# A change to a kernel

A Trainium2 kernel in Tile. Each change is traced through the code before it is run; then its result is given, and at the end why.

## The inputs

From the reference program:

~~~python
kernel_name = 'mk_hybrid_d2_jaxref_r8_2f08df'
~~~

The reference program's inputs, by name, type and shape:

~~~text
L0_attn_a_hidden_states: float32 [1, 1024, 256]
L0_attn_a_Wq: float32 [256, 256]
L0_attn_a_bq: float32 [256]
L0_attn_a_Wk: float32 [256, 256]
L0_attn_a_bk: float32 [256]
L0_attn_a_Wv: float32 [256, 256]
L0_attn_a_bv: float32 [256]
L0_attn_a_Wo: float32 [256, 256]
L0_attn_a_bo: float32 [256]
L0_attn_a_truth_gate: float32 [1]
L0_attn_a_balance_gate: float32 [1]
L0_attn_a_order_gate: float32 [1]
L0_attn_a_justice_gate: float32 [1]
L0_attn_a_harmony_gate: float32 [1]
L0_attn_b_Wq: float32 [256, 192]
L0_attn_b_Wk: float32 [256, 192]
L0_attn_b_Wv: float32 [256, 384]
L0_attn_b_Wa: float32 [256, 6]
L0_attn_b_Wb: float32 [256, 6]
L0_attn_b_Wg: float32 [256, 384]
L0_attn_b_Wo: float32 [384, 256]
L0_attn_b_conv_wq: float32 [192, 4]
L0_attn_b_conv_wk: float32 [192, 4]
L0_attn_b_conv_wv: float32 [384, 4]
L0_attn_b_A_log: float32 [6]
L0_attn_b_dt_bias: float32 [6]
L0_attn_b_norm_weight: float32 [64]
L0_ffn_W_up: float32 [1024, 256]
L0_ffn_W_gate: float32 [1024, 256]
L0_ffn_W_down: float32 [256, 1024]
L1_attn_a_key: float32 [2, 256, 256]
L1_attn_a_value: float32 [2, 256, 256]
L1_attn_a_Wqkv: float32 [768, 256]
L1_attn_a_Wproj: float32 [256, 256]
L1_attn_a_bproj: float32 [256]
L1_attn_b_Wqd: float32 [256, 64]
L1_attn_b_Wqu: float32 [64, 256]
L1_attn_b_Wqr: float32 [64, 1024]
L1_attn_b_Wkvd: float32 [256, 64]
L1_attn_b_Wku: float32 [64, 256]
L1_attn_b_Wvu: float32 [64, 256]
L1_attn_b_Wkr: float32 [256, 64]
L1_attn_b_Wo: float32 [256, 256]
L1_ffn_gate_w: float32 [8, 256]
L1_ffn_w_up: float32 [704, 256]
L1_ffn_w_gate: float32 [704, 256]
L1_ffn_w_down: float32 [256, 704]
L1_ffn_up_A: float32 [8, 16, 256]
L1_ffn_up_B: float32 [8, 704, 16]
L1_ffn_gate_A: float32 [8, 16, 256]
L1_ffn_gate_B: float32 [8, 704, 16]
L1_ffn_down_A: float32 [8, 16, 704]
L1_ffn_down_B: float32 [8, 256, 16]
~~~

## The kernel

This version passes the check below. Parts that the changes do not touch are left out, as marked.

~~~python
from collections import deque
from contextlib import ExitStack
from functools import partial
import numpy as np
import concourse.bacc as bacc
import concourse.bass as bass
import concourse.tile as tile
from concourse import bass_isa, mybir
from concourse._compat import with_exitstack
from concourse.bass_utils import run_bass_kernel_spmd
F32 = mybir.dt.float32
AF = mybir.ActivationFunctionType
ALU = mybir.AluOpType
AX = mybir.AxisListType
PSUM = bass.MemoryType.PSUM
P = 128
S = 1024
D = 256
NT = S // P
KC = D // P
HALF = 512
NH = 16
RD, NOPE = 64, 16
DQK = RD + NOPE
DH, DK, DV = 6, 32, 64
FF = 1024
# ... lines 27 to 35 stand in the diff
    pe, dve, act, pool = nc.tensor, nc.vector, nc.scalar, nc.gpsimd
    const = ctx.enter_context(tc.tile_pool(name="const", bufs=1))
    xpool = ctx.enter_context(tc.tile_pool(name="x", bufs=1))
    def load(p, name, src, shape, eng=None):
        t = p.tile(shape, F32, tag=name, name=name)
        (eng or nc.sync).dma_start(out=t, in_=src)
        return t
    def rows(ap):
        return ap.rearrange("(k p) n -> p k n", p=P)
    def everywhere(p, name, n):
        return load(p, name, w[name].partition_broadcast(P), [P, n])
    copies = [0]
    def evacuate(dst, src):
        copies[0] += 1
        if copies[0] % 2:
            dve.tensor_copy(dst, src)
        else:
            act.copy(dst, src)
    x = xpool.tile([P, NT, D], F32, tag="x", name="x")
    for i in range(NT):
        nc.sync.dma_start(out=x[:, i, :], in_=w["x"][i * P : (i + 1) * P, :])
    sq = load(const, "squares", w["squares"].rearrange("n p m -> p n m"), [P, SPREAD + 4, P])
    ident = sq[:, IDENT, :]
    ones = const.tile([P, P], F32, tag="ones", name="ones")
# ... lines 60 to 63 left out
    norms = ctx.enter_context(tc.tile_pool(name="ln", bufs=2))
    HT = HALF // P
    class Norm:
        def __init__(self):
            self.xT = xpool.tile([P, KC, S], F32, tag="xT", name="xT", bufs=2)
            self.left = [self.steps(hf) for hf in range(2)]
        def steps(self, hf):
            tiles = range(hf * HT, (hf + 1) * HT)
            mv = norms.tile([P, HT, 2], F32, tag="mv", name="mv")
            for n, i in enumerate(tiles):
                st = norms.tile([P, 6], F32, tag="st", name="st")
# ... lines 75 to 81 left out
            for n, i in enumerate(tiles):
                xn = norms.tile([P, D], F32, tag="xn", name="xn")
                dve.tensor_scalar(xn, x[:, i, :], mv[:, n, 0:1], rstd[:, n : n + 1], ALU.subtract, ALU.mult)
                pt = self.bank()[:, : KC * P].rearrange("p (k n) -> p k n", k=KC)
# ... lines 86 to 89 left out
        def step(self, hf, bank):
            self.bank = bank
            if self.left[hf] is not None and next(self.left[hf], self) is self:
                self.left[hf] = None
            return self.left[hf] is not None
        def need(self, hf, bank):
            while self.step(hf, bank):
                pass
    def mm(ps, pairs):
        for n, (a, b) in enumerate(pairs):
            pe.matmul(ps, lhsT=a, rhs=b, start=(n == 0), stop=(n == len(pairs) - 1))
    def project_T(pp, tag, wt, c0, n, srcs, use, bufs=2):
        for hf in range(2):
            ps = pp.tile([P, HALF], F32, tag=tag, name=tag, bufs=bufs)
            mm(
                ps[:n],
                [(wt[:, k, c0 : c0 + n], srcs[:, k, hf * HALF : (hf + 1) * HALF]) for k in range(KC)],
            )
            use(slice(hf * HALF, (hf + 1) * HALF), ps[:n])
    GH = 4
# ... lines 110 to 113 left out
        for u, (g, hf) in enumerate(UNITS):
# ... lines 115 to 122 left out
        maxima, weights, sums, turned = {}, {}, {}, {}
        O = {}
        chores = deque()
        def bank(name="ln"):
            return pp.tile([P, HALF], F32, tag="st", name=name, bufs=3)
# ... lines 128 to 223 left out
            raw = ap.tile([P, HALF], F32, tag="raw", name="raw", bufs=1)
# ... lines 225 to 303 left out
    def values(pp, V, i, pairs, bias=None):
        ps = pp.tile([P, HALF], F32, tag="st", name="pv", bufs=3)[:, :D]
        mm(ps, pairs)
        src = ps.rearrange("p (h d) -> p h d", d=16)
        if bias is None:
            evacuate(V[:, i, :, :16], src)
        else:
            dve.tensor_tensor(V[:, i, :, :16], src, bias.rearrange("p (h d) -> p h d", d=16), ALU.add)
# ... lines 312 to 314 left out
        ps = bank("po")[:, :D]
# ... lines 316 to 319 left out
        xT = norm.xT
# ... lines 321 to 324 left out
        def bank(name="ln"):
            return pp.tile([P, HALF], F32, tag="st", name=name, bufs=3)
# ... lines 327 to 350 left out
    def attn_a(wt, norm, after):
        with (
            tc.tile_pool(name="a1", bufs=1) as a1,
            tc.tile_pool(name="a2", bufs=2) as a2,
            tc.tile_pool(name="a_ps", bufs=2, space=PSUM) as pp,
# ... lines 356 to 374 left out
    def attn_c(wt, norm, after):
        with (
            tc.tile_pool(name="c1", bufs=1) as a1,
            tc.tile_pool(name="c2", bufs=2) as a2,
            tc.tile_pool(name="c_ps", bufs=2, space=PSUM, reuse_waits="tile") as pp,
# ... lines 380 to 386 left out
    def attn_d(wt, wo, free, norm, after):
        xT = norm.xT
        scale = float(DQK) ** -0.5
        with (
            tc.tile_pool(name="d1", bufs=1) as a1,
            tc.tile_pool(name="d_ps", bufs=2, space=PSUM, reuse_waits="tile") as pp,
        ):
            for hf in range(2):
                norm.need(hf, lambda: pp.tile([P, HALF], F32, tag="st", name="ln", bufs=3))
# ... lines 396 to 399 left out
            V = a1.tile([P, NT, NH, 32], F32, tag="V", name="V")
            blank_values(V)
            latents = ExitStack()
            a2 = latents.enter_context(tc.tile_pool(name="d2", bufs=2))
# ... lines 404 to 408 left out
                by = a2.tile([P, HALF], F32, tag="by", name="by")
# ... lines 410 to 418 left out
            def beside(out_a, out_b, wn, c0, a, b, cols):
                for r, dst, src in ((0, out_a, a), (RD, out_b, b)):
                    pe.matmul(
                        dst, lhsT=wt[wn][r : r + RD, c0 : c0 + P], rhs=src[r : r + RD, cols], start=True, stop=True
# ... lines 423 to 440 left out
            with tc.tile_pool(name="d3", bufs=2) as a2:
# ... lines 442 to 447 left out
        dve.tensor_reduce(part, wt, AX.X, ALU.add, apply_absolute_value=True)
# ... lines 449 to 458 left out
    def ffn(wt, norm, after):
        xT = norm.xT
        with (
            tc.tile_pool(name="f2", bufs=2, reuse_waits="tile") as f2,
            tc.tile_pool(name="f_ps", bufs=2, space=PSUM, reuse_waits="tile") as pp,
        ):
            def bank():
                return pp.tile([P, HALF], F32, tag="po", name="ln")
            norm.need(0, bank)
            for hf in range(2):
                cols = slice(hf * HALF, (hf + 1) * HALF)
                hT = f2.tile([P, FF // P, HALF], F32, tag="hT", name="hT")
                for e in range(FF // P):
                    pu = pp.tile([P, HALF], F32, tag="pu", name="pu")
                    pg = pp.tile([P, HALF], F32, tag="pg", name="pg")
                    for ps, wn in ((pu, "f_wu"), (pg, "f_wg")):
                        mm(ps, [(wt[wn][:, k, e * P : (e + 1) * P], xT[:, k, cols]) for k in range(KC)])
                    sl = f2.tile([P, HALF], F32, tag="sl", name="sl")
                    act.activation(sl, pu, AF.Silu)
                    dve.tensor_tensor(hT[:, e, :], sl, pg, ALU.mult)
                    if e >= 1:
                        (after if hf else norm).step(1 - hf, bank)
                for t in range(HALF // P):
                    i = hf * (HALF // P) + t
                    po = bank()[:, :D]
                    mm(po, [(hT[:, e, t * P : (t + 1) * P], wt["f_wd"][:, e, :]) for e in range(FF // P)])
                    dve.tensor_tensor(x[:, i, :], x[:, i, :], po, ALU.add)
# ... lines 486 to 744 stand in the diff
            tc.tile_pool(name="m1", bufs=1, reuse_waits="tile") as m1,
            tc.tile_pool(name="m2", bufs=2, reuse_waits="tile") as m2,
            tc.tile_pool(name="m_ps", bufs=3, space=PSUM, reuse_waits="tile") as pp,
        ):
            def bank(tag, name):
                return pp.tile([P, HALF], F32, tag=tag, name=name, bufs=2 if tag == "py" else 3)
            for hf in range(2):
                norm.need(hf, lambda: bank("py", "ln"))
            pairs = [(hf, e) for hf in range(2) for e in range(HIDC)]
            banks, z, hs, ld, tops_of = {}, {}, {}, {}, {}
            def part(n):
                hf, e = pairs[n]
                rows_ = min(P, HID - e * P)
                return hf, slice(hf * HALF, (hf + 1) * HALF), e, rows_, slice(e * P, e * P + rows_)
            def base(n):
                if n in banks or n >= len(pairs):
                    return
                hf, cols, e, r, es = part(n)
                banks[n] = bank("pu", "pu"), bank("pg", "pg")
                for ps, wn in zip(banks[n], ("m_up", "m_gate_w")):
                    for k in range(KC):
                        pe.matmul(ps[:r], lhsT=wt[wn][:, k, es], rhs=xT[:, k, cols], start=(k == 0), stop=False)
            masks = [m1.tile([P, S], F32, tag=f"mask{n}", name=f"mask{n}") for n in range(5)]
            pl = bank("py", "pl")[:, : NT * EXP].rearrange("p (c e) -> p c e", e=EXP)
# ... lines 769 to 772 left out
            with tc.tile_pool(name="m3", bufs=1) as m3:
                lg = m3.tile([P, NT, EXP], F32, tag="lg", name="lg")
                dve.tensor_copy(lg, pl)
                shape = [P, NT, EXP]
# ... lines 777 to 779 left out
                first = m3.tile([P, NT], F32, tag="first", name="first")
# ... lines 781 to 793 left out
                sums = m3.tile([P, 2], F32, tag="sums", name="sums")
# ... lines 795 to 798 left out
                pt = bank("py", "pt2")[:, :2]
# ... lines 800 to 808 left out
                for c in range(0, NT, 4):
                    pt = bank("py", "ptm")[: 4 * EXP]
# ... lines 811 to 832 left out
                    hs[hf] = m2.tile([P, HIDC, HALF], F32, tag="hs", name="hs")
# ... lines 834 to 859 left out
            def down(hf):
                for t in range(HALF // P):
                    i = hf * (HALF // P) + t
                    ts = slice(t * P, (t + 1) * P)
                    po = bank(("pu", "pg")[t % 2], "po")[:, :D]
# ... lines 865 to 902 left out
    def load_c(p):
        t = {n: load(p, n, rows(w[n]), [P, w[n].shape[0] // P, w[n].shape[1]]) for n in ("c_wq", "c_wk", "c_wv", "c_wo")}
        t["c_bo"] = everywhere(p, "c_bo", D)
        return t
    def load_d(p):
        t = {n: load(p, n, rows(w[n]), [P, w[n].shape[0] // P, w[n].shape[1]]) for n in ("d_wqd", "d_wkvd", "d_wkr")}
        for n in ("d_wqr", "d_wn", "d_wvu", "cos", "sin"):
            t[n] = load(p, n, w[n], list(w[n].shape))
        return t
    def load_m(p):
        t = {
            n: load(p, n, rows(w[n]), [P, w[n].shape[0] // P, w[n].shape[1]], pool)
            for n in ("m_gate", "m_up", "m_gate_w", "m_down", "m_up_A", "m_gate_A", "m_down_A")
        }
        for n in ("m_up_B", "m_gate_B", "m_down_B", "m_order", "m_spread"):
            t[n] = load(p, n, w[n], list(w[n].shape), pool)
        return t
    def load_f(p):
        t = {}
        with (
            tc.tile_pool(name="f_raw", bufs=2) as rp,
            tc.tile_pool(name="f_tot", bufs=1, space=PSUM) as pp,
        ):
            for n in ("f_wu", "f_wg", "f_wd"):
                k, m = w[n].shape[0] // P, w[n].shape[1]
                raw = rp.tile([P, k, m], F32, tag="raw", name="raw")
                nc.sync.dma_start(out=raw, in_=rows(w[n]))
# ... lines 930 to 937 stand in the diff
            wa = load_a(pa)
            wf = load_f(w0)
            wb = load_b(w0)
            n_f = Norm()
            attn_a(wa, n_a, n_f)
        n_b = Norm()
# ... lines 944 to 949 stand in the diff
        wm = load_m(w1)
        wo = load(w1, "d_wo", rows(w["d_wo"]), [P, NH // GH, D])
        n_m = Norm()
        attn_c(wc, n_c, n_m)
        right.close()
        wd = load_d(right.enter_context(tc.tile_pool(name="w_d", bufs=1, side="right")))
        n_d = Norm()
        moe(wm, n_m, n_d)
        n_m = Norm()
        attn_d(wd, wo, right.close, n_d, n_m)
        moe(wm, n_m, None)
    for i in range(NT):
# ... lines 962 to 971 stand in the diff
    cos, sin = np.tile(np.cos(ang), (1, 2)).T, np.tile(np.sin(ang), (1, 2)).T
    sin = np.concatenate([-sin[: RD // 2], sin[RD // 2 :]])
    kind, expert, rank = np.arange(4 * EXP)[:, None] // EXP, np.arange(4 * EXP)[:, None] % EXP, c // RANK
    one, two = ((kind == j) & (expert == rank) for j in range(2))
    every = rank == rank
    spread = [one, two, 1.0 * two - one, (kind == 2) & every, (kind == 3) & every]
    c32 = {
        "m_spread": np.stack([np.asarray(s, np.float32) for s in spread], 1),
        "squares": np.stack([np.asarray(s, np.float32) for s in squares]),
        "cos": np.tile(cos, (2, 1)),
        "sin": np.tile(sin, (2, 1)),
        "extra": (np.arange(P) % 32 == 16)[:, None],
        "m_order": np.tile(np.arange(EXP, 0, -1), (P, 1)),
    }
    return {k: np.ascontiguousarray(v, dtype=np.float32) for k, v in c32.items()}
def _layouts(i):
    i = {k: np.asarray(v) for k, v in i.items()}
    def pad_heads(wt):
        return np.pad(wt.reshape(-1, NH, 16), ((0, 0), (0, 0), (0, 16))).reshape(-1, NH * 32)
    a, b, c, d, m = "L0_attn_a_", "L0_attn_b_", "L1_attn_a_", "L1_attn_b_", "L1_ffn_"
    w = {"x": i[a + "hidden_states"].reshape(S, D)}
    for n in "qk":
        w["a_w" + n] = pad_heads(i[a + "W" + n].T)
        w["a_b" + n] = pad_heads(i[a + "b" + n][None]).reshape(4, P).T
# ... lines 996 to 1005 left out
    cq, ck, cv = (qkv[:, n].reshape(NH * 16, D).T for n in range(3))
# ... lines 1007 to 1041 left out
~~~

## The check

Each version is built for the chip and then run in the instruction-level simulator with its race detector on. The run must end, and the outputs must be finite and agree with the reference within bounds. A version can fail by a data race, a semaphore race, a deadlock, NaN or inf, wrong values, a read of memory that it has not written, or a refusal by the build. The simulator fills memory that was never written with NaN and refuses most reads of bytes that still belong to an earlier tile. Tile gives a tile its slot at its first write; tiles of one tag take their slots in the order in which the code first writes them, while other ready work may be reordered; a deadlock over slots is found when the kernel is built. The race detector takes semaphore waits and drains, with what follows from them, as order. Queue order serves between TensorE's matmuls and transposes, except in the row-tile case below; on another engine it does not order a compute instruction's write after an earlier compute instruction's read, whatever the distance. It also counts as data races, when nothing orders them, two engines on one PSUM bank and 32-partition quadrant, reads included; two matmuls from different row tiles of one tiling mode into one bank and quadrant; and two Pool instructions in which different Q7 cores both read or both write the same 16 partitions, the cores being counted from each operand's start partition. A wait on an engine's compute instruction covers its earlier compute instructions. Most reads of SBUF or PSUM bytes last written under another tensor's name are refused, padding included.

## Change 1, to the kernel above

~~~diff
--- before.py
+++ after.py
@@ -27,9 +27,7 @@
 HID, EXP, RANK = 704, 8, 16
 HIDC = 6
 NEG = -1.0e30
-IDENT, LE, GT, CAUSAL, SUMS, OFF1T, OFF2 = range(7)
-SPREAD = OFF2 + 6
-LEVELS = (2, 4, 8, 16, 32, 64)
+IDENT, LE, GT, CAUSAL, SUMS, SPREAD = range(6)
 @with_exitstack
 def hybrid_kernel(ctx: ExitStack, tc: tile.TileContext, w: dict, out: bass.AP):
     nc = tc.nc
@@ -486,259 +484,416 @@
     def attn_b(wt, norm, after):
         xT = norm.xT
         GRP = 3
-        with tc.tile_pool(name="b1", bufs=1) as b1:
-            with tc.tile_pool(name="n_ps", bufs=2, space=PSUM, reuse_waits="tile") as pp:
+        HC = NT // 2
+        BL = 32
+        NB = P // BL
+        ROWS = GRP * DK
+        with (
+            tc.tile_pool(name="b1", bufs=1) as b1,
+            tc.tile_pool(name="b2", bufs=2) as b2,
+            tc.tile_pool(name="b_ps", bufs=5, space=PSUM, reuse_waits="tile") as pp,
+            tc.tile_pool(name="b_dram", bufs=1, space=bass.MemoryType.DRAM) as dp,
+        ):
+            def bank(name="u"):
+                return pp.tile([P, HALF], F32, tag="u", name=name)
+            def small(name, p=b1):
+                return p.tile([P, NT, DH], F32, tag=name, name=name)
+            qk = b1.tile([P, NT, 2 * DH, DK], F32, tag="qk", name="qk")
+            vb = b1.tile([P, NT, DH, DV], F32, tag="vb", name="vb")
+            heads4 = b1.tile([P, NB], F32, tag="heads4", name="heads4")
+            pool.memset(heads4, 0.0)
+            for n in range(NB):
+                pool.memset(heads4[n * BL : (n + 1) * BL, n : n + 1], 1.0)
+            own = b1.tile([ROWS, 2, GRP, DV], F32, tag="own", name="own")
+            pool.memset(own, 0.0)
+            for n in range(GRP):
+                pool.memset(own[n * DK : (n + 1) * DK, :, n, :], 1.0)
+            ck = b1.tile([P, NT, 4, DH], F32, tag="ck", name="ck")
+            cq = b1.tile([P, NT, 2, DH], F32, tag="cq", name="cq")
+            beta, g = small("beta"), small("g")
+            eT = b1.tile([ROWS, NT, 2], F32, tag="eT", name="eT")
+            le6 = sq[:, LE : LE + 1, :].to_broadcast([P, DH, P])
+            def decays(gb, ss, p):
+                eR, eG = small("eR", p), small("eG", p)
+                act.activation(beta, gb[:, :, DH:], AF.Sigmoid)
+                av, ea, u, ln, sp, t1 = (small(n, p) for n in ("av", "ea", "u", "ln", "sp", "t1"))
+                dve.tensor_tensor(
+                    av, gb[:, :, :DH], wt["b_dt_bias"][:, None, :].to_broadcast([P, NT, DH]), ALU.add
+                )
+                act.activation(ea, av, AF.Abs)
+                act.activation(ea, ea, AF.Exp, scale=-1.0)
+                dve.tensor_scalar(u, ea, 1.0, None, ALU.add)
+                act.activation(ln, u, AF.Ln)
+                dve.tensor_scalar(u, u, -1.0, None, ALU.add)
+                dve.tensor_scalar(t1, u, 0.0, None, ALU.is_equal)
+                dve.tensor_tensor(u, u, t1, ALU.add)
+                dve.reciprocal(u, u)
+                dve.tensor_tensor(u, u, ea, ALU.mult)
+                dve.tensor_tensor(ln, ln, u, ALU.mult)
+                dve.tensor_tensor(t1, t1, ea, ALU.mult)
+                dve.tensor_tensor(ln, ln, t1, ALU.add)
+                dve.scalar_tensor_tensor(sp, av, 0.0, ln, ALU.max, ALU.add)
+                ea_log = p.tile([P, DH], F32, tag="ea_log", name="ea_log")
+                act.activation(ea_log, wt["b_A_log"], AF.Exp)
+                dve.scalar_tensor_tensor(
+                    g, sp, -1.0, ea_log[:, None, :].to_broadcast([P, NT, DH]), ALU.mult, ALU.mult
+                )
+                gf = g.rearrange("p c h -> p (c h)")
+                for dst, lhsT in ((eG, sq[:, LE, :]), (eR, sq[:, GT, :])):
+                    ps = bank("pe")[:, : NT * DH]
+                    pe.matmul(ps, lhsT=lhsT, rhs=gf, start=True, stop=True)
+                    act.activation(dst.rearrange("p c h -> p (c h)"), ps, AF.Exp)
+                ps = bank("pe")[:ROWS, : NT * 2]
+                for n in range(GRP):
+                    pe.matmul(
+                        ps[n * DK : (n + 1) * DK],
+                        lhsT=ones[:, :DK],
+                        rhs=g.rearrange("p c (g h) -> p c g h", h=GRP)[:, :, :, n],
+                        start=True,
+                        stop=True,
+                    )
+                act.activation(eT.rearrange("p c g -> p (c g)"), ps, AF.Exp)
+                act.activation(ss, ss, AF.Sqrt)
+                dve.reciprocal(ss, ss)
+                dve.tensor_scalar(cq[:, :, 0, :], ss[:, :, :DH], float(DK) ** -0.5, None, ALU.mult)
+                dve.tensor_tensor(cq[:, :, 1, :], cq[:, :, 0, :], eG, ALU.mult)
+                dve.tensor_copy(ck[:, :, 0, :], ss[:, :, DH:])
+                dve.tensor_tensor(ck[:, :, 1, :], ss[:, :, DH:], beta, ALU.mult)
+                dve.tensor_tensor(ck[:, :, 2, :], ss[:, :, DH:], eR, ALU.mult)
+                dve.scalar_tensor_tensor(ck[:, :, 3, :], ck[:, :, 1, :], -1.0, eG, ALU.mult, ALU.mult)
+            def channels(cv, j, pn):
+                raw = cv.tile([P, 3 + S], F32, tag="raw", name="raw")
+                pool.memset(raw[:, 0:3], 0.0)
                 for hf in range(2):
-                    norm.need(hf, lambda: pp.tile([P, HALF], F32, tag="ln", name="ln"))
-            gb = b1.tile([P, NT, 2 * DH], F32, tag="gb", name="gb")
-            with tc.tile_pool(name="g_ps", bufs=1, space=PSUM) as pp:
-                pg = pp.tile([P, NT, 2 * DH], F32, tag="pg", name="pg")
+                    ps = bank("pj")
+                    cols = slice(hf * HALF, (hf + 1) * HALF)
+                    mm(ps, [(wt["b_wqkv"][:, k, j * P : (j + 1) * P], xT[:, k, cols]) for k in range(KC)])
+                    act.copy(raw[:, 3 + cols.start : 3 + cols.stop], ps)
+                yield
+                acc = cv.tile([P, S], F32, tag="acc", name="acc")
+                dve.tensor_scalar(acc, raw[:, 0:S], wt["b_conv"][:, j, 0:1], None, ALU.mult)
+                for i in range(1, 4):
+                    dve.scalar_tensor_tensor(
+                        acc, raw[:, i : i + S], wt["b_conv"][:, j, i : i + 1], acc, ALU.mult, ALU.add
+                    )
+                yield
+                act.activation(acc, acc, AF.Silu)
+                if pn is not None:
+                    act.activation(raw[:, :S], acc, AF.Square)
+                dst = (qk if j < 3 else vb).rearrange("p c h d -> p c (h d)")
+                for c in range(0, NT, 4):
+                    pt = bank("pt").rearrange("p (i n) -> p i n", i=4)
+                    for i in range(4):
+                        pe.transpose(pt[:, i, :], acc[:, (c + i) * P : (c + i + 1) * P], ident)
+                    evacuate(dst[:, c : c + 4, (j % 3) * P : (j % 3 + 1) * P], pt)
+                    yield
+                if pn is not None:
+                    for c in range(NT):
+                        pe.matmul(
+                            pn[:, c, j * NB : (j + 1) * NB],
+                            lhsT=raw[:, c * P : (c + 1) * P],
+                            rhs=heads4,
+                            start=True,
+                            stop=True,
+                        )
+                    yield
+            am, qGT, kB = {}, {}, {}
+            dA = [dp.tile([HC * NB * DH, BL * BL], F32, tag=f"dA{n}", name=f"dA{n}") for n in range(2)]
+            dX = [dp.tile([HC * NB * DH, BL * BL], F32, tag=f"dX{n}", name=f"dX{n}") for n in range(2)]
+            dXT = [dp.tile([HC * NB * DH, BL * BL], F32, tag=f"dXT{n}", name=f"dXT{n}") for n in range(2)]
+            def blocks(d, c, b):
+                r = ((c % HC) * NB + b) * DH
+                return d[c // HC][r : r + DH].rearrange("h (i j) -> i h j", i=BL)
+            def two_of(eng, p, name, c, n):
+                t = p.tile([P, 2, DH, DK], F32, tag=name, name=name)
+                eng.tensor_tensor(
+                    t,
+                    qk[:, c, None, DH:, :].to_broadcast([P, 2, DH, DK]),
+                    ck[:, c, n : n + 2, :, None].to_broadcast([P, 2, DH, DK]),
+                    ALU.mult,
+                )
+                return t
+            def prepare(c):
+                kA = two_of(dve, b2, "kA", c, 0)
+                qA = b2.tile([P, 2, DH, DK], F32, tag="qA", name="qA")
+                pool.tensor_tensor(
+                    qA,
+                    qk[:, c, None, :DH, :].to_broadcast([P, 2, DH, DK]),
+                    cq[:, c, :, :, None].to_broadcast([P, 2, DH, DK]),
+                    ALU.mult,
+                )
+                gm = b2.tile([P, DH, P], F32, tag="gm", name="gm", bufs=1)
+                pool.tensor_tensor(gm, le6, g[:, c, :, None].to_broadcast([P, DH, P]), ALU.mult)
+                yield
+                dT = b2.tile([P, DH, P], F32, tag="dT", name="dT")
+                for h0 in range(0, DH, GRP):
+                    pd = bank("pd")[:, : GRP * P].rearrange("p (h n) -> p h n", h=GRP)
+                    pe.matmul(pd, lhsT=sq[:, GT, :], rhs=gm[:, h0 : h0 + GRP, :], start=True, stop=True)
+                    act.activation(dT[:, h0 : h0 + GRP, :], pd, AF.Exp)
+                pool.tensor_tensor(dT, dT, le6, ALU.mult)
+                yield
+                kqT = b2.tile([ROWS, 2, 3, P], F32, tag="kqT", name="kqT", bufs=1)
+                qGT[c] = b2.tile([ROWS, 2, P], F32, tag="qGT", name="qGT", bufs=NT)
+                for n in range(2):
+                    hs = slice(n * GRP, (n + 1) * GRP)
+                    pt = bank("pt")[:ROWS].rearrange("p (i n) -> p i n", i=4)
+                    for i, src in enumerate((kA[:, 0, hs], kA[:, 1, hs], qA[:, 0, hs], qA[:, 1, hs])):
+                        pe.transpose(pt[:, i, :], src.rearrange("p h d -> p (h d)"), ident)
+                    act.copy(kqT[:, n], pt[:, :3, :])
+                    act.copy(qGT[c][:, n], pt[:, 3, :])
+                    yield
+                am[c] = b2.tile([P, DH, 2, P], F32, tag="am", name="am", bufs=NT - 1)
+                for n in range(2):
+                    made = []
+                    for i in range(GRP):
+                        r = slice(i * DK, (i + 1) * DK)
+                        pk = bank("pk")[:, : 2 * P].rearrange("p (i n) -> p i n", i=2)
+                        pe.matmul(pk, lhsT=kqT[r, n, 0, :], rhs=kqT[r, n, 1:, :], start=True, stop=True)
+                        made.append(pk)
+                    for i, pk in enumerate(made):
+                        h = n * GRP + i
+                        dve.tensor_tensor(
+                            am[c][:, h], pk, dT[:, h : h + 1, :].to_broadcast([P, 2, P]), ALU.mult
+                        )
+                    yield
+                for b in range(NB):
+                    r = slice(b * BL, (b + 1) * BL)
+                    nc.sync.dma_start(out=blocks(dA, c, b), in_=am[c][r, :, 0, r])
+                yield
+            xi, xiT = {}, {}
+            def invert(hf, p):
+                n = HC * NB * DH
+                A = p.tile([n, BL, BL], F32, tag="A", name="A", bufs=1)
+                nc.sync.dma_start(out=A.rearrange("p i j -> p (i j)"), in_=dA[hf])
+                X = pp.tile([P, BL, BL], F32, tag="X", name="X", bufs=1)[:n]
+                dve.memset(X, 0.0)
+                dve.memset(X.rearrange("p i j -> p (i j)")[:, 0 :: BL + 1], 1.0)
+                yield
+                for j in range(BL - 1):
+                    m, k = BL - 1 - j, j + 1
+                    by = p.tile([n, BL * BL // 4], F32, tag="by", name="by")[:, : m * k]
+                    by = by.rearrange("p (i j) -> p i j", i=m)
+                    dve.tensor_tensor(
+                        by,
+                        X[:, j : j + 1, :k].to_broadcast([n, m, k]),
+                        A[:, j, k:, None].to_broadcast([n, m, k]),
+                        ALU.mult,
+                    )
+                    dve.tensor_tensor(X[:, k:, :k], X[:, k:, :k], by, ALU.subtract)
+                    yield
+                for dst, src, copy in ((dX, X, act.copy), (dXT, X.rearrange("p i j -> p j i"), dve.tensor_copy)):
+                    flat = p.tile([n, BL, BL], F32, tag="flat", name="flat", bufs=1)
+                    copy(flat, src)
+                    nc.sync.dma_start(out=dst[hf], in_=flat.rearrange("p i j -> p (i j)"))
+                yield
+                for c in range(hf * HC, (hf + 1) * HC):
+                    xi[c], xiT[c] = still[c % HC]
+                    for b in range(NB):
+                        r = slice(b * BL, (b + 1) * BL)
+                        nc.sync.dma_start(out=xiT[c][r, :, r], in_=blocks(dXT, c, b))
+                        if b < 3:
+                            cols = r if b < 2 else slice(0, BL)
+                            nc.sync.dma_start(out=xi[c][r, :, cols], in_=blocks(dX, c, b))
+                    yield
+            pds, wT = {}, {}
+            def complete(c, p):
+                a, x_, xt = am[c], xi[c], xiT[c]
+                lo, hi = slice(0, BL), slice(BL, 2 * BL)
+                kB[c] = two_of(pool, p, "kB", c, 2)
+                def at(m, half):
+                    return slice((2 * m + half) * BL, (2 * m + half + 1) * BL)
+                ps = bank("py")[:, : DH * BL].rearrange("p (h n) -> p h n", h=DH)
+                for m in range(2):
+                    for h in range(DH):
+                        pe.matmul(
+                            ps[at(m, 1), h, :], lhsT=a[at(m, 0), h, 0, at(m, 1)], rhs=x_[at(m, 0), h, lo],
+                            start=True, stop=True,
+                        )
+                y = p.tile([P, DH, BL], F32, tag="y", name="y")
+                act.copy(y[at(0, 1)], ps[at(0, 1)])
+                act.copy(y[at(1, 1)], ps[at(1, 1)])
+                yield
+                px = bank("px")[:, : DH * BL].rearrange("p (h n) -> p h n", h=DH)
+                for h in range(DH):
+                    pe.matmul(px[hi, h, :], lhsT=xt[hi, h, hi], rhs=y[hi, h, :], start=True, stop=True)
+                dve.tensor_scalar(x_[hi, :, lo], px[hi], -1.0, None, ALU.mult)
+                pz = bank("pz")[:, : DH * BL].rearrange("p (h n) -> p h n", h=DH)
+                for m in range(2):
+                    for h in range(DH):
+                        pe.matmul(
+                            pz[at(m, 0), h, :], lhsT=y[at(m, 1), h, :], rhs=xt[at(m, 1), h, at(m, 1)],
+                            start=True, stop=True,
+                        )
+                for m in range(2):
+                    dve.tensor_scalar(xt[at(m, 0), :, at(m, 1)], pz[at(m, 0)], -1.0, None, ALU.mult)
+                yield
+                up, dn = slice(0, 2 * BL), slice(2 * BL, 4 * BL)
+                ps = bank("py")[:, : DH * 2 * BL].rearrange("p (h n) -> p h n", h=DH)
+                for h in range(DH):
+                    pe.matmul(ps[dn, h, :], lhsT=a[up, h, 0, dn], rhs=x_[up, h, :], start=True, stop=True)
+                y = p.tile([P, DH, 2 * BL], F32, tag="y2", name="y2")
+                act.copy(y[dn], ps[dn])
+                yield
+                pz = bank("pz")[:, : DH * 2 * BL].rearrange("p (h n) -> p h n", h=DH)
+                for h in range(DH):
+                    pe.matmul(pz[up, h, :], lhsT=y[dn, h, :], rhs=xt[dn, h, dn], start=True, stop=True)
+                dve.tensor_scalar(xt[up, :, dn], pz[up], -1.0, None, ALU.mult)
+                yield
+                pds[c] = pp.tile([P, DH, DV], F32, tag="pd", name="pd", bufs=1)
+                for h in range(DH):
+                    pe.matmul(
+                        pds[c][:, h, :], lhsT=xt[:, h, :], rhs=vb[:, c, h, :],
+                        start=(h == 0), stop=(c == 0 and h == DH - 1),
+                    )
+                if c:
+                    pw = bank("pw")[:ROWS, : 2 * P].rearrange("p (g n) -> p g n", g=2)
+                    for h in range(DH):
+                        r = slice(h % GRP * DK, (h % GRP + 1) * DK)
+                        pe.matmul(
+                            pw[r, h // GRP, :], lhsT=kB[c][:, 1, h, :], rhs=xt[:, h, :], start=True, stop=True
+                        )
+                    wT[c] = p.tile([ROWS, 2, P], F32, tag="wT", name="wT")
+                    act.copy(wT[c], pw)
+                yield
+            states, done = [None], []
+            def chain(c, p):
+                state = states[-1]
+                pd = pds.pop(c)
+                if c:
+                    for n in range(2):
+                        pe.matmul(
+                            pd[:, n * GRP : (n + 1) * GRP, :].rearrange("p h d -> p (h d)"),
+                            lhsT=wT[c][:, n, :], rhs=state[:, n].rearrange("p h d -> p (h d)"),
+                            start=False, stop=(n == 1),
+                        )
+                de = p.tile([P, DH, DV], F32, tag="de", name="de")
+                act.copy(de, pd)
+                yield
+                if c + 1 < NT:
+                    ps = bank("ps")[:ROWS, : 2 * GRP * DV].rearrange("p (g h d) -> p g h d", g=2, h=GRP)
+                    for n in range(2):
+                        pe.matmul(
+                            ps[:, n].rearrange("p h d -> p (h d)"),
+                            lhsT=kB[c][:, 0, n * GRP : (n + 1) * GRP, :].rearrange("p h d -> p (h d)"),
+                            rhs=de[:, n * GRP : (n + 1) * GRP, :].rearrange("p h d -> p (h d)"),
+                            start=True,
+                            stop=True,
+                        )
+                    new = p.tile([ROWS, 2, GRP, DV], F32, tag="state", name="state")
+                    states.append(new)
+                    dve.tensor_tensor(new, ps, own, ALU.mult)
+                    if c:
+                        for n in range(2):
+                            dve.scalar_tensor_tensor(
+                                new[:, n], state[:, n], eT[:, c, n : n + 1], new[:, n], ALU.mult, ALU.add
+                            )
+                    yield
+                po = bank("po")[:, : DH * DV].rearrange("p (h d) -> p h d", h=DH)
+                for h in range(DH):
+                    pe.matmul(
+                        po[:, h, :], lhsT=am[c][:, h, 1, :], rhs=de[:, h, :],
+                        start=(h == 0), stop=(c == 0 and h == DH - 1),
+                    )
+                if c:
+                    for n in range(2):
+                        pe.matmul(
+                            po[:, n * GRP : (n + 1) * GRP, :].rearrange("p h d -> p (h d)"),
+                            lhsT=qGT[c][:, n, :], rhs=state[:, n].rearrange("p h d -> p (h d)"),
+                            start=False, stop=(n == 1),
+                        )
+                evacuate(vb[:, c], po)
+                done.append(c)
+                yield
+            def in_turn(*steps):
+                steps = list(steps)
+                while steps:
+                    steps = [s for s in steps if next(s, steps) is not steps]
+                    yield
+            def one_by_one(*steps):
+                for s in steps:
+                    yield from s
+            def run(*steps):
+                for _ in in_turn(*steps):
+                    pass
+            with tc.tile_pool(name="cv", bufs=2) as cv:
+                for hf in range(2):
+                    norm.need(hf, bank)
+                pg = bank("pg")[:, : NT * 2 * DH].rearrange("p (c n) -> p c n", c=NT)
                 for i in range(NT):
                     mm(pg[:, i, :], [(xT[:, k, i * P : (i + 1) * P], wt["b_wab"][:, k, :]) for k in range(KC)])
+                gb = cv.tile([P, NT, 2 * DH], F32, tag="gb", name="gb", bufs=1)
                 evacuate(gb, pg)
-            def small(name):
-                return b1.tile([P, NT, DH], F32, tag=name, name=name)
-            beta = small("beta")
-            act.activation(beta, gb[:, :, DH:], AF.Sigmoid)
-            av, ea, u, ln, sp, t1 = (small(n) for n in ("av", "ea", "u", "ln", "sp", "t1"))
-            dve.tensor_tensor(
-                av, gb[:, :, :DH], wt["b_dt_bias"][:, None, :].to_broadcast([P, NT, DH]), ALU.add
-            )
-            act.activation(ea, av, AF.Abs)
-            act.activation(ea, ea, AF.Exp, scale=-1.0)
-            dve.tensor_scalar(u, ea, 1.0, None, ALU.add)
-            act.activation(ln, u, AF.Ln)
-            dve.tensor_scalar(u, u, -1.0, None, ALU.add)
-            dve.tensor_scalar(t1, u, 0.0, None, ALU.is_equal)
-            dve.tensor_tensor(u, u, t1, ALU.add)
-            dve.reciprocal(u, u)
-            dve.tensor_tensor(u, u, ea, ALU.mult)
-            dve.tensor_tensor(ln, ln, u, ALU.mult)
-            dve.tensor_tensor(t1, t1, ea, ALU.mult)
-            dve.tensor_tensor(ln, ln, t1, ALU.add)
-            dve.scalar_tensor_tensor(sp, av, 0.0, ln, ALU.max, ALU.add)
-            ea_log = b1.tile([P, DH], F32, tag="ea_log", name="ea_log")
-            act.activation(ea_log, wt["b_A_log"], AF.Exp)
-            g = small("g")
-            dve.scalar_tensor_tensor(
-                g, sp, -1.0, ea_log[:, None, :].to_broadcast([P, NT, DH]), ALU.mult, ALU.mult
-            )
-            gf = g.rearrange("p c h -> p (c h)")
-            eG, eR, bG = small("eG"), small("eR"), small("bG")
-            eT = b1.tile([DK, NT, DH], F32, tag="eT", name="eT")
-            with tc.tile_pool(name="d_ps", bufs=1, space=PSUM) as pp:
-                for dst, lhsT, n in ((eG, sq[:, LE, :], P), (eR, sq[:, GT, :], P), (eT, ones[:, :DK], DK)):
-                    ps = pp.tile([P, NT * DH], F32, tag="ps", name="ps")
-                    pe.matmul(ps[:n], lhsT=lhsT, rhs=gf, start=True, stop=True)
-                    act.activation(dst.rearrange("p c h -> p (c h)"), ps[:n], AF.Exp)
-            dve.tensor_tensor(bG, beta, eG, ALU.mult)
-            qk = b1.tile([P, NT, 2 * DH, DK], F32, tag="qk", name="qk")
-            vb = b1.tile([P, NT, DH, DV], F32, tag="vb", name="vb")
-            with (
-                tc.tile_pool(name="cv", bufs=2) as cv,
-                tc.tile_pool(name="cv_ps", bufs=2, space=PSUM) as pp,
-            ):
-                for j in range(6):
-                    raw = cv.tile([P, 3 + S], F32, tag="raw", name="raw")
-                    pool.memset(raw[:, 0:3], 0.0)
-                    project_T(
-                        pp, "pj", wt["b_wqkv"], j * P, P, xT,
-                        lambda cols, ps: act.copy(raw[:, 3 + cols.start : 3 + cols.stop], ps),
-                    )
-                    acc = cv.tile([P, S], F32, tag="acc", name="acc")
-                    dve.tensor_scalar(acc, raw[:, 0:S], wt["b_conv"][:, j, 0:1], None, ALU.mult)
-                    for i in range(1, 4):
-                        dve.scalar_tensor_tensor(
-                            acc, raw[:, i : i + S], wt["b_conv"][:, j, i : i + 1], acc, ALU.mult, ALU.add
+                pn = pp.tile([P, NT, 2 * DH], F32, tag="pd", name="pn", bufs=1)
+                first, second, third = (channels(cv, j, pn) for j in range(3))
+                run(one_by_one(first, third), second)
+                ss = cv.tile([P, NT, 2 * DH], F32, tag="ss", name="ss", bufs=1)
+                dve.tensor_copy(ss, pn)
+                decays(gb, ss, cv)
+                def values():
+                    for j in range(3, 6):
+                        yield from channels(cv, j, None)
+                    for c in range(NT):
+                        pool.tensor_tensor(
+                            vb[:, c], vb[:, c], beta[:, c, :, None].to_broadcast([P, DH, DV]), ALU.mult
                         )
-                    act.activation(acc, acc, AF.Silu)
-                    dst = (qk if j < 3 else vb).rearrange("p c h d -> p c (h d)")
-                    for c in range(0, NT, 4):
-                        pt = pp.tile([P, 4, P], F32, tag="pt", name="pt")
-                        for i in range(4):
-                            pe.transpose(pt[:, i, :], acc[:, (c + i) * P : (c + i + 1) * P], ident)
-                        evacuate(dst[:, c : c + 4, (j % 3) * P : (j % 3 + 1) * P], pt)
-            ss = b1.tile([P, NT, 2 * DH], F32, tag="ss", name="ss")
-            with tc.tile_pool(name="sqp", bufs=1) as sp_:
-                s2 = sp_.tile([P, NT, 2 * DH, DK], F32, tag="s2", name="s2")
-                pool.tensor_tensor(s2, qk, qk, ALU.mult)
-                dve.reduce_sum(ss, s2, axis=AX.X)
-            act.activation(ss, ss, AF.Sqrt)
-            dve.reciprocal(ss, ss)
-            dve.tensor_scalar(ss[:, :, :DH], ss[:, :, :DH], float(DK) ** -0.5, None, ALU.mult)
-            def scaled(dst, src, by, n):
-                for c in range(NT):
-                    (dve, pool)[c % 2].tensor_tensor(
-                        dst[:, c], src[:, c], by[:, c, :, None].to_broadcast([P, by.shape[2], n]), ALU.mult
-                    )
-            scaled(qk, qk, ss, DK)
-            kn = qk[:, :, DH:, :]
-            scaled(vb, vb, beta, DV)
-            o = b1.tile([P, NT, DH, DV], F32, tag="o", name="o")
-            st = b1.tile([DK, DH, DV], F32, tag="st", name="st")
-            le3 = sq[:, LE : LE + 1, :].to_broadcast([P, GRP, P])
-            id3 = sq[:, IDENT : IDENT + 1, :].to_broadcast([P, GRP, P])
-            with (
-                tc.tile_pool(name="b2", bufs=2) as b2,
-                tc.tile_pool(name="u_ps", bufs=6, space=PSUM) as up,
-                tc.tile_pool(name="q_ps", bufs=2, space=PSUM) as qp,
-            ):
-                def bank():
-                    return up.tile([P, GRP, P], F32, tag="u", name="u_ps", padded_shape=[P, 4, P])
-                def group(c, h0, made):
-                    hs = range(GRP)
-                    kb = b2.tile([P, GRP, DK], F32, tag="kb", name="kb")
-                    pool.tensor_tensor(
-                        kb,
-                        kn[:, c, h0 : h0 + GRP, :],
-                        beta[:, c, h0 : h0 + GRP, None].to_broadcast([P, GRP, DK]),
-                        ALU.mult,
-                    )
-                    gm = b2.tile([P, GRP, P], F32, tag="gm", name="gm")
-                    pool.tensor_tensor(
-                        gm, le3, g[:, c, h0 : h0 + GRP, None].to_broadcast([P, GRP, P]), ALU.mult
-                    )
-                    yield
-                    pd = bank()
-                    pe.matmul(pd, lhsT=sq[:, GT, :], rhs=gm, start=True, stop=True)
-                    dT = b2.tile([P, GRP, P], F32, tag="dT", name="dT")
-                    act.activation(dT, pd, AF.Exp)
-                    pool.tensor_tensor(dT, dT, le3, ALU.mult)
-                    yield
-                    kqT = b2.tile([DK, GRP, 3, P], F32, tag="kqT", name="kqT", bufs=4)
-                    am = b2.tile([P, GRP, 2, P], F32, tag="am", name="am", bufs=4)
-                    for h in hs:
-                        pt = bank()
-                        for n, src in enumerate((kn[:, c, h0 + h, :], kb[:, h, :], qk[:, c, h0 + h, :])):
-                            pe.transpose(pt[:DK, n, :], src, ident)
-                        evacuate(kqT[:, h], pt[:DK])
+                run(in_turn(prepare(0), prepare(1)), values())
+            with tc.tile_pool(name="b3", bufs=2) as b3:
+                still = [
+                    (
+                        b3.tile([P, DH, 2 * BL], F32, tag=f"xi{n}", name=f"xi{n}", bufs=1),
+                        b3.tile([P, DH, P], F32, tag=f"xiT{n}", name=f"xiT{n}", bufs=1),
+                    )
+                    for n in range(HC)
+                ]
+                for pair in still:
+                    for t in pair:
+                        pool.memset(t, 0.0)
+                run(prepare(2), prepare(3))
+                run(invert(0, b3), one_by_one(in_turn(prepare(4), prepare(5))))
+                def turns(c0, c1):
+                    for c in range(c0, c1 + 1):
+                        todo = []
+                        if c < c1:
+                            todo.append(complete(c, b3))
+                        if c > c0:
+                            todo.append(chain(c - 1, b3))
+                        yield from in_turn(*todo)
+                def until_one_is_done():
+                    while not done:
                         yield
-                    for h in hs:
-                        pk = bank()
-                        pe.matmul(pk[:, :2, :], lhsT=kqT[:, h, 0, :], rhs=kqT[:, h, 1:, :], start=True, stop=True)
-                        dve.tensor_tensor(
-                            am[:, h], pk[:, :2, :], dT[:, h : h + 1, :].to_broadcast([P, 2, P]), ALU.mult
-                        )
-                        yield
-                    xi = b2.tile([P, GRP, P], F32, tag="xi", name="xi")
-                    xiT = b2.tile([P, GRP, P], F32, tag="xiT", name="xiT", bufs=4)
-                    off1 = sq[:, OFF1T : OFF1T + 1, :].to_broadcast([P, GRP, P])
-                    pool.tensor_tensor(xiT, am[:, :, 0, :], off1, ALU.mult)
-                    dve.tensor_tensor(xiT, id3, xiT, ALU.subtract)
-                    yield
-                    pt = bank()
-                    for h in hs:
-                        pe.transpose(pt[:, h, :], xiT[:, h, :], ident)
-                    act.copy(xi, pt)
-                    yield
-                    for n, b in enumerate(LEVELS):
-                        ps = bank()
-                        for h in hs:
-                            pe.matmul(ps[:, h, :], lhsT=am[:, h, 0, :], rhs=xi[:, h, :], start=True, stop=True)
-                        y = b2.tile([P, GRP, P], F32, tag="y", name="y", bufs=4)
-                        off = sq[:, OFF2 + n : OFF2 + n + 1, :].to_broadcast([P, GRP, P])
-                        dve.tensor_tensor(y, ps, off, ALU.mult)
-                        yield
-                        if n + 1 < len(LEVELS):
-                            py = bank()
-                            for h in hs:
-                                pe.matmul(py[:, h, :], lhsT=xiT[:, h, :], rhs=y[:, h, :], start=True, stop=True)
-                            dve.tensor_tensor(xi, xi, py, ALU.subtract)
-                        pz = bank()
-                        for h in hs:
-                            pe.matmul(pz[:, h, :], lhsT=y[:, h, :], rhs=xiT[:, h, :], start=True, stop=True)
-                        dve.tensor_tensor(xiT, xiT, pz, ALU.subtract)
-                        yield
-                    made[c, h0] = kqT, am, xiT
-                def chunk(c, made):
-                    heads = [(h, *made[c, h // GRP * GRP], h % GRP) for h in range(DH)]
-                    def seq(n):
-                        return qp.tile([P, DH, DV], F32, tag="q", name="q_ps")[:n]
-                    def by(t):
-                        return t[:, c, :, None].to_broadcast([t.shape[0], DH, DV])
-                    kd = b2.tile([P, DH, DK], F32, tag="kd", name="kd")
-                    pool.tensor_tensor(
-                        kd, kn[:, c], eR[:, c, :, None].to_broadcast([P, DH, DK]), ALU.mult
-                    )
-                    r = vb[:, c]
-                    if c:
-                        pk = seq(P)
-                        for h, kqT, am, xiT, j in heads:
-                            pe.matmul(pk[:, h, :], lhsT=kqT[:, j, 0, :], rhs=st[:, h, :], start=True, stop=True)
-                        r = b2.tile([P, DH, DV], F32, tag="r", name="r")
-                        dve.tensor_tensor(r, pk, by(bG), ALU.mult)
-                        dve.tensor_tensor(r, vb[:, c], r, ALU.subtract)
-                        yield
-                        pq = seq(P)
-                        for h, kqT, am, xiT, j in heads:
-                            pe.matmul(pq[:, h, :], lhsT=kqT[:, j, 2, :], rhs=st[:, h, :], start=True, stop=True)
-                        dve.tensor_tensor(o[:, c], pq, by(eG), ALU.mult)
-                        pool.tensor_tensor(st, st, by(eT), ALU.mult)
-                        yield
-                    pd = seq(P)
-                    for h, kqT, am, xiT, j in heads:
-                        pe.matmul(pd[:, h, :], lhsT=xiT[:, j, :], rhs=r[:, h, :], start=True, stop=True)
-                    de = b2.tile([P, DH, DV], F32, tag="de", name="de")
-                    act.copy(de, pd)
-                    yield
-                    ps = seq(DK)
-                    for h in range(DH):
-                        pe.matmul(ps[:, h, :], lhsT=kd[:, h, :], rhs=de[:, h, :], start=True, stop=True)
-                    if c:
-                        dve.tensor_tensor(st, st, ps, ALU.add)
-                    else:
-                        dve.tensor_copy(st, ps)
-                    yield
-                    po = seq(P)
-                    for h, kqT, am, xiT, j in heads:
-                        pe.matmul(po[:, h, :], lhsT=am[:, j, 1, :], rhs=de[:, h, :], start=True, stop=True)
-                    if c:
-                        dve.tensor_tensor(o[:, c], o[:, c], po, ALU.add)
-                    else:
-                        act.copy(o[:, c], po)
-                    yield
-                def in_turn(*steps):
-                    steps = list(steps)
-                    while steps:
-                        steps = [s for s in steps if next(s, steps) is not steps]
-                made = {}
-                for c in range(NT + 1):
-                    todo = [group(c, h0, made) for h0 in range(0, DH, GRP)] if c < NT else []
-                    in_turn(*todo, *([chunk(c - 1, made)] if c else []))
+                run(one_by_one(prepare(6), until_one_is_done(), prepare(7), invert(1, b3)), turns(0, HC))
+                run(turns(HC, NT))
             ro = small("ro")
             with tc.tile_pool(name="sqo", bufs=1) as sp_:
                 s2 = sp_.tile([P, NT, DH, DV], F32, tag="s2", name="s2")
-                pool.tensor_tensor(s2, o, o, ALU.mult)
+                pool.tensor_tensor(s2, vb, vb, ALU.mult)
                 dve.reduce_sum(ro, s2, axis=AX.X)
             act.activation(ro, ro, AF.Sqrt, bias=eps, scale=1.0 / DV)
             dve.reciprocal(ro, ro)
-            with (
-                tc.tile_pool(name="b3", bufs=2) as b3,
-                tc.tile_pool(name="o_ps", bufs=2, space=PSUM) as pp,
-            ):
+            with tc.tile_pool(name="b4", bufs=2) as b3:
                 for c in range(NT):
-                    pg = pp.tile([P, DH, DV], F32, tag="pg", name="pg")
+                    pg = bank("pg")[:, : DH * DV].rearrange("p (h d) -> p h d", h=DH)
                     mm(pg, [(xT[:, k, c * P : (c + 1) * P], wt["b_wg"][:, k, :]) for k in range(KC)])
                     gt = b3.tile([P, DH, DV], F32, tag="gt", name="gt")
                     act.activation(gt, pg, AF.Silu)
                     dve.tensor_tensor(
-                        o[:, c], o[:, c], ro[:, c, :, None].to_broadcast([P, DH, DV]), ALU.mult
+                        vb[:, c], vb[:, c], ro[:, c, :, None].to_broadcast([P, DH, DV]), ALU.mult
                     )
                     pool.tensor_tensor(
                         gt, gt, wt["b_norm"][:, None, :].to_broadcast([P, DH, DV]), ALU.mult
                     )
-                    dve.tensor_tensor(gt, o[:, c], gt, ALU.mult)
-                    pt = pp.tile([P, 3, P], F32, tag="pt", name="pt")
+                    dve.tensor_tensor(gt, vb[:, c], gt, ALU.mult)
+                    pt = bank("pt")[:, : 3 * P].rearrange("p (i n) -> p i n", i=3)
                     flat = gt.rearrange("p h d -> p (h d)")
                     for k in range(3):
                         pe.transpose(pt[:, k, :], flat[:, k * P : (k + 1) * P], ident)
                     oT = b3.tile([P, 3, P], F32, tag="oT", name="oT")
                     evacuate(oT, pt)
-                    ps = pp.tile([P, D], F32, tag="ps", name="ps")
+                    ps = bank("pw")[:, :D]
                     mm(ps, [(oT[:, k, :], wt["b_wo"][:, k, :]) for k in range(3)])
                     dve.tensor_tensor(x[:, c, :], x[:, c, :], ps, ALU.add)
                     if c >= HT:
-                        after.step(0, lambda: pp.tile([P, HALF], F32, tag="ln", name="ln"))
+                        after.step(0, bank)
     def moe(wt, norm, after):
         xT = norm.xT
         with (
@@ -930,8 +1085,6 @@
                 t[n] = p.tile([P, k, m], F32, tag=n, name=n)
                 ternary(rp, pp, raw.rearrange("p k n -> p (k n)"), t[n].rearrange("p k n -> p (k n)"))
         return t
-    right = ExitStack()
-    wc = load_c(right.enter_context(tc.tile_pool(name="w_c", bufs=1, side="right")))
     n_a = Norm()
     with tc.tile_pool(name="w_0", bufs=1) as w0:
         with tc.tile_pool(name="w_a", bufs=1) as pa:
@@ -944,6 +1097,8 @@
         ffn(wf, n_f, n_b)
         n_f = Norm()
         attn_b(wb, n_b, n_f)
+        right = ExitStack()
+        wc = load_c(right.enter_context(tc.tile_pool(name="w_c", bufs=1, side="right")))
         n_c = Norm()
         ffn(wf, n_f, n_c)
     with tc.tile_pool(name="w_1", bufs=1) as w1:
@@ -962,10 +1117,8 @@
         nc.sync.dma_start(out=out[i * P : (i + 1) * P, :], in_=x[:, i, :])
 def _constants():
     r, c = np.arange(P)[:, None], np.arange(P)[None, :]
-    def off(b):
-        return (r // (2 * b) == c // (2 * b)) & ((r // b) % 2 == 1) & ((c // b) % 2 == 0)
     sums = r == c // 32 * 32 + 16
-    squares = [r == c, r <= c, r > c, np.where(c <= r, 0.0, NEG), sums, off(1).T, *map(off, LEVELS)]
+    squares = [r == c, r <= c, r > c, np.where(c <= r, 0.0, NEG), sums]
     squares += [r == 4 * t + c // 32 for t in range(4)]
     freqs = 1.0 / 10000.0 ** (np.arange(0, RD, 2, dtype=np.float32) / RD)
     ang = np.outer(np.arange(S, dtype=np.float32), freqs)
~~~

### Trace

1. Hunks in order.
 - Constants: `OFF1T`, `OFF2` and `LEVELS` go. `SPREAD` becomes 5, so `sq` is [128, 9, 128].
 - `attn_b`: rewritten around generators. PSUM pool `b_ps` has tag "u" bufs=5, tag "pd" bufs=1 and tag "X" bufs=1. New DRAM tiles `dA`, `dX`, `dXT`. SBUF pool `b2` has `kA`, `qA`, `dT` with 2 slots, `gm` and `kqT` with bufs=1, `qGT` with bufs=8 and `am` with bufs=7. Pools `cv`, `b3`, `b4` are used in turn.
 - Output tail: works on `vb` in place of `o`.
 - Top level: `load_c` and `right` move to after `attn_b`.
 - `_constants`: `off` and seven squares removed.

2. Constants. `squares` holds 5 entries plus 4, nine in all. `load(const, "squares", ..., [P, SPREAD + 4, P])` asks for nine. `le6` reads index 1, `sq[:, GT, :]` index 2. Counts agree.

3. PSUM space. A "u" tile is 512 fp32, one bank, so five banks. `pn` [128, 8, 12] is 384 bytes and `pds` [128, 6, 64] is 1536 bytes: one bank. `X` [128, 32, 32] is 4096 bytes: two banks. 5 + 1 + 2 = 8 banks, exactly what there is.

4. Do matmuls from different row tiles share a bank and quadrant? In `complete`, the "py" matmuls for m=0 read rows 0-31 and write partitions 32-63; for m=1 they read rows 64-95 and write 96-127. The quadrants are disjoint. "pz" reads rows 32-63 and 96-127 and writes 0-31 and 64-95, also disjoint. In `prepare`, row tiles 0, 32 and 64 write all 128 partitions, but each has its own `pk = bank("pk")`, so its own bank. Nothing shared there.

5. The inversion. `n = HC * NB * DH` is 96, and `blocks` reaches row 15*6+6 = 96. `by` holds m*k elements with m+k=32, at most 256, and its tile is 1024//4 = 256. For j=0, k=1: X[1:, :1] -= X[0, :1]*A[0, 1:]. For j=15: m=k=16, 256 elements. For j=30: k=31, m=1. That is forward substitution with A transposed, the intended inverse. Each VectorE instruction has at most one PSUM tensor input (`X`), with `A` or `by` in SBUF, which the Trainium skill's page "PSUM — Partial Sum Buffer" requires. Operands are legal.

6. `am` has seven slots for eight chunks. `until_one_is_done()` yields until `done` has an entry, and `done.append(c)` follows the last read of `am[0]` in `chain(0)`. So `prepare(7)` is issued after that read and closes this ring.

7. The one-slot tags of `prepare` under `run(in_turn(prepare(0), prepare(1)), values())`. One outer turn advances the inner `in_turn` once, meaning one step of prepare(0), then one step of prepare(1), then one step of `values()`.
 - `gm`: turn 1 writes gm0 and then gm1. gm1 needs gm0 released. gm0 is read by the two "pd" matmuls of prepare(0) in turn 2, which come before any "u" tile of prepare(1) that needs gm1. Those matmuls need nothing from gm1. No cycle here.

8. `kqT`, bufs=1, by turns.
 - Turn 3: prepare(0) takes a "pt" bank and runs `act.copy(kqT[:, n], pt[:, :3, :])` for n=0, giving kqT0 the only slot. prepare(1) takes its own "pt" bank, then its copy is the first write of kqT1. That write needs every access of kqT0 finished.
 - Turn 4: the same for n=1. prepare(0) fills `kqT0[:, 1]`. prepare(1)'s copies of `kqT` still wait; its two "pt" banks stay held.
 - Turn 5: prepare(0) writes three "pk" banks from `kqT0[r, 0, ...]`. Two held banks plus three fill the five, and the DVE multiplies by `dT` free them, so this turn can proceed. prepare(1) then traces its three "pk" banks, each first written by `pe.matmul(pk, lhsT=kqT[r, n, 0, :], rhs=kqT[r, n, 1:, :], ...)` with kqT1.
 - Turn 6: prepare(0) traces three more "pk" banks, reading `kqT0[r, 1, ...]`. These are the last reads of kqT0.

9. Can turn 6's matmuls of prepare(0) overtake turn 5's of prepare(1)? Both write fresh tiles of tag "u", and tiles of one tag get their slots in the code's order of first writes. Turn 6's banks therefore come after prepare(1)'s turn 5 banks. The chain is:
 - kqT1's first write waits for the release of kqT0;
 - that release waits for prepare(0)'s n=1 `pk` matmuls;
 - those wait, by tag order, for prepare(1)'s n=0 `pk` tiles to be first written;
 - those matmuls read kqT1.
 The cycle is closed. More free PSUM banks would not matter, since it is the order of the tag that binds. `reuse_waits="tile"` is on a pool; nothing printed shows it changing that order.

10. Does any step separation break it? The only yields are one after each n in both loops, so the two generators stay in lockstep from turn 1; `values()` only adds more "u" tiles in between. `run(prepare(2), prepare(3))` and `in_turn(prepare(4), prepare(5))` repeat the pattern. Only 6 and 7 run singly.

11. Remaining places. `chain` and `complete` interleave at c and c-1: `pds` has one slot, and in a turn `complete(c)` reaches it in its fifth step, while `chain(c-1)` copies `pd` to `de` in its first. `kB` and `wT` take two slots with two chunks alive. The zeroed `still` tiles are rewritten in the same blocks for the second half, and those DMAs depend on earlier readers through the tiles. `xi` and `xiT` are fully set by `pool.memset(t, 0.0)` before partial reads. The `load_c` move gives `wc` its tiles before `attn_c` uses them. The SBUF total cannot be formed, as `load_b` and other parts are left out.

12. Weighing. PSUM space, row tiles, the substitution and the `am` ring hold. The one-slot `kqT` shared by two lockstep `prepare` generators forms a slot cycle with tag "u" that needs no particular timing and would be met when slots are allocated at build, before any value is computed. The forecast is a deadlock over slots.

Verdict before the run: it deadlocks (chance of passing: 8 in 100).

### Result

The version deadlocked.

~~~text
DeadlockException: Deadlock detected!
Tile X_3978 (needed by I-3979, InstMemset from kernel.py::669) is waiting for a slot of tag 'X' (without tag= or offset=, a tile's tag is its name) of pool 'b_ps' (bufs=1); all of that tag's slots are held by X_3401.
Tile kqT_3127 (needed by I-3134, InstTensorCopy from kernel.py::642) is waiting for a slot of tag 'kqT' (without tag= or offset=, a tile's tag is its name) of pool 'b2' (bufs=1); all of that tag's slots are held by kqT_3118.
Tile gm_3303 (needed by I-3304, InstTensorTensor from kernel.py::626) is waiting for a slot of tag 'gm' (without tag= or offset=, a tile's tag is its name) of pool 'b2' (bufs=1); all of that tag's slots are held by gm_3297.
Tile kA_3404 (needed by I-3405, InstTensorTensor from kernel.py::609) is waiting for a slot of tag 'kA' (without tag= or offset=, a tile's tag is its name) of pool 'b2' (bufs=2); all of that tag's slots are held by kA_3293, kA_3299.
Tile qA_3406 (needed by I-3407, InstTensorTensor from kernel.py::619) is waiting for a slot of tag 'qA' (without tag= or offset=, a tile's tag is its name) of pool 'b2' (bufs=2); all of that tag's slots are held by qA_3295, qA_3301.
If the tiles on a line above must be live at the same time, raise bufs= for their tag or give some of them another tag.
  line 1191, in kernel: with tile.TileContext(nc) as tc:
~~~

## Trying a fix

Steps 8 to 10 found this: `kqT_3127`, the second chunk's tile, waits for the only slot, held by `kqT_3118`, whose last reads stand behind its readers in the order of tag "u". `gm_3303`, `kA_3404`, `qA_3406` and `X_3978` wait further down. Both `n` loops become one, with half-sized `kqT` tiles.

~~~diff
--- before.py
+++ after.py
@@ -633,5 +633,5 @@
                 pool.tensor_tensor(dT, dT, le6, ALU.mult)
                 yield
-                kqT = b2.tile([ROWS, 2, 3, P], F32, tag="kqT", name="kqT", bufs=1)
+                am[c] = b2.tile([P, DH, 2, P], F32, tag="am", name="am", bufs=NT - 1)
                 qGT[c] = b2.tile([ROWS, 2, P], F32, tag="qGT", name="qGT", bufs=NT)
                 for n in range(2):
@@ -640,14 +640,13 @@
                     for i, src in enumerate((kA[:, 0, hs], kA[:, 1, hs], qA[:, 0, hs], qA[:, 1, hs])):
                         pe.transpose(pt[:, i, :], src.rearrange("p h d -> p (h d)"), ident)
-                    act.copy(kqT[:, n], pt[:, :3, :])
+                    kqT = b2.tile([ROWS, 3, P], F32, tag="kqT", name="kqT", bufs=2)
+                    act.copy(kqT, pt[:, :3, :])
                     act.copy(qGT[c][:, n], pt[:, 3, :])
                     yield
-                am[c] = b2.tile([P, DH, 2, P], F32, tag="am", name="am", bufs=NT - 1)
-                for n in range(2):
                     made = []
                     for i in range(GRP):
                         r = slice(i * DK, (i + 1) * DK)
                         pk = bank("pk")[:, : 2 * P].rearrange("p (i n) -> p i n", i=2)
-                        pe.matmul(pk, lhsT=kqT[r, n, 0, :], rhs=kqT[r, n, 1:, :], start=True, stop=True)
+                        pe.matmul(pk, lhsT=kqT[r, 0, :], rhs=kqT[r, 1:, :], start=True, stop=True)
                         made.append(pk)
                     for i, pk in enumerate(made):
~~~

Each of two lockstep chunks now holds one `kqT` slot of 1536 bytes, 3072 in all as before. A chunk's second tile waits only for `pk` matmuls traced earlier, so the cycle is gone. `gm` keeps one slot, but its readers stand before anything that needs the next `gm`. `am` still waits for `done`. The risks are an SBUF total near the limit and a race or wrong value that the deadlock hid, in the inversion or the state chain. Chance of passing: 77 in 100.

The patched version passed the check.

The run confirms that two half-sized `kqT` slots and one joined loop break the ring; the patched version was not run on a chip. The pairs of `prepare` stay in lockstep and `kqT` keeps its 3072 bytes. Given up is the separation of a chunk's transposes from its `pk` products. Its second set of four transposes now follows its first three products in code order. No other place to mend shows, and `gm` with one slot passed.

## Why change 1 failed

The deciding rule is stated with the check: tiles of one tag are first written in the order of the code. A one-slot tile shared by generators in lockstep is therefore safe only if the holder's last readers need no tile that stands behind the waiter's own readers. Before the change `kqT` had `bufs=4`, enough for the two `group` generators and two more tiles.

On a chip. The build stops while the instructions are being ordered, so no program exists and nothing reaches a chip.

The trace in hindsight. Steps 8 and 9 decided it and hold. The message prints no line for tag "u", so that link rests on the order rule and the code; the pass of the patched version fits it. Step 10 is wrong that the only yields are those in the two loops: `prepare` also yields after `gm`, after `dT` and after its DMAs. Both generators do so alike, so the lockstep it argues for holds. Step 7 cleared `gm` as a cause, and the pass with `gm` still at `bufs=1` bears that out. The deadlock also shows that `reuse_waits="tile"` did not lift the ring, which step 9 left open. Step 3's bank sum and step 6's `am` ring fit the pass of the patched version.

To carry over. When generators that are advanced in turn share a tag with fewer slots than the tiles they keep alive, check whether a holder's last reads need tiles of another tag that the code first writes after tiles depending on the tile that waits for the slot. If the last reads of every slot's holder do, the slots form a ring.
